# A change to a kernel

A Trainium2 kernel in raw Bass. Each change is traced through the code before it is run; then its result is given, and at the end why.

## The inputs

From the reference program:

~~~python
kernel_name = 'mk_decoder_postln_d2_seqx_r8_4d0361'
~~~

The reference program's inputs, by name, type and shape:

~~~text
x: float32 [4, 256, 128]
ctx_1024: float32 [4, 256, 128]
L0_attn_Wq: float32 [128, 1024]
L0_attn_bq: float32 [1024]
L0_attn_Wk: float32 [128, 1024]
L0_attn_bk: float32 [1024]
L0_attn_Wv: float32 [128, 1024]
L0_attn_bv: float32 [1024]
L0_attn_Wo: float32 [1024, 128]
L0_attn_bo: float32 [128]
L0_xattn_Wq: float32 [128, 1024]
L0_xattn_Wkv: float32 [128, 2048]
L0_xattn_Wo: float32 [1024, 128]
L0_xattn_null_kv: float32 [2, 64]
L0_xattn_q_scale: float32 [64]
L0_xattn_k_scale: float32 [64]
L0_xattn_ln_in_g: float32 [128]
L0_xattn_ln_in_b: float32 [128]
L0_xattn_ln_ctx_g: float32 [128]
L0_xattn_ln_ctx_b: float32 [128]
L0_xattn_ln_out_g: float32 [128]
L0_xattn_ln_out_b: float32 [128]
L0_ffn_ln1_g: float32 [128]
L0_ffn_ln1_b: float32 [128]
L0_ffn_ln2_g: float32 [128]
L0_ffn_ln2_b: float32 [128]
L0_ffn_Wq: float32 [128, 128]
L0_ffn_bq: float32 [128]
L0_ffn_Wk: float32 [128, 128]
L0_ffn_bk: float32 [128]
L0_ffn_Wv: float32 [128, 128]
L0_ffn_bv: float32 [128]
L0_ffn_Wp: float32 [128, 128]
L0_ffn_bp: float32 [128]
L0_ffn_gate_W: float32 [128, 8]
L0_ffn_gate_b: float32 [8]
L0_ffn_exp_W1: float32 [8, 128, 512]
L0_ffn_exp_b1: float32 [8, 512]
L0_ffn_exp_W2: float32 [8, 512, 128]
L0_ffn_exp_b2: float32 [8, 128]
L1_attn_Wq: float32 [128, 128]
L1_attn_bq: float32 [128]
L1_attn_Wk: float32 [128, 128]
L1_attn_bk: float32 [128]
L1_attn_Wv: float32 [128, 128]
L1_attn_bv: float32 [128]
L1_ffn_w1_w: float32 [512, 128]
L1_ffn_w1_s: float32 [512]
L1_ffn_w2_w: float32 [512, 128]
L1_ffn_w2_s: float32 [512]
L1_ffn_h1_w: float32 [512, 512]
L1_ffn_h1_s: float32 [512]
L1_ffn_h2_w: float32 [512, 512]
L1_ffn_h2_s: float32 [512]
L1_ffn_w3_w: float32 [128, 512]
L1_ffn_w3_s: float32 [128]
~~~

## The kernel

This version passes the check below. Parts that the changes do not touch are left out, as marked.

~~~python
from contextlib import ExitStack
import concourse.bass as bass
from concourse import mybir
F32 = mybir.dt.float32
BF16 = mybir.dt.bfloat16
I32 = mybir.dt.int32
U32 = mybir.dt.uint32
ALU = mybir.AluOpType
ACT = mybir.ActivationFunctionType
AX = mybir.AxisListType
B, S, D = 4, 256, 128
P = 128
NC = B * S // P
CB = S // P
H, A = 16, 64
PAIRS = H // 2
HD = D // H
E, FF = 8, 4 * D
# ... lines 19 to 47 left out
    def step(self, ins):
        self.done(ins)
        self.eng.wait_ge(self.sem, self.n)
def decoder(nc, t):
    ctx = ExitStack()
    with ctx:
        def sb(name, shape, dt=F32):
            return ctx.enter_context(nc.sbuf_tensor(name, shape, dt))
        def sem(name):
            return ctx.enter_context(nc.semaphore(name))
        RING = 4
        ring = ctx.enter_context(nc.psum_tensor("ring", [P, RING, 512], F32))
        ptb = ctx.enter_context(nc.psum_tensor("ptb", [P, CB, 512], F32))
        obank = ctx.enter_context(nc.psum_tensor("obank", [P, 512], F32))
        misc = ctx.enter_context(nc.psum_tensor("misc", [P, 512], F32))
# ... lines 63 to 66 left out
        ident = sb("ident", [P, P])
        CONSTS = [-0.5, LN_EPS, float(A) ** 0.5, -float(A) ** 0.5]
        const = sb("const", [P, len(CONSTS), 64])
        C_wq, C_wk, C_wv, C_wp = [sb("C_w" + n, [P, D]) for n in "qkvp"]
        M_gw, M_b2 = sb("M_gw", [P, E]), sb("M_b2", [E, D])
# ... lines 72 to 74 left out
        def col(name, i=0, lo=0, hi=P):
            o = COLS[name][0] + i
            return cols[lo:hi, o:o + 1]
# ... lines 78 to 86 left out
        xn_all = sb("xn_all", [P, NC * P])
        hat = sb("hat", [P, NC, D])
# ... lines 89 to 94 left out
        def take(shape):
            lo, n = taken[0], 1
            for d in shape[1:]:
                n *= d
            taken[0] += n
            assert taken[0] <= ARENA
            names = "abcd"[:len(shape) - 1]
            return arena[0:shape[0], lo:lo + n].rearrange(f"p ({' '.join(names)}) -> p {' '.join(names)}",
                                                          **dict(zip(names, shape[1:])))
# ... lines 104 to 107 left out
        ksq, qsq = take([P, CB * H, A]), take([P, PAIRS, S])
        ktok = [take([P, CB, H * A]) for i in range(2)]
        qT_all = [take([P, PAIRS, S]) for i in range(2)]
        vtok = [take([P, CB, H * A]) for i in range(2)]
# ... lines 112 to 118 stand in the diff
        ssn = take([P, 2, 8 * PAIRS])
        rqt = take([P, 4 * PAIRS])
        negmax, sums, rsum, prq, nrq, snr, mins, pn, pnarg = [take([P, 2, PAIRS, CB, 2]) for i in range(9)]
# ... lines 122 to 128 left out
        loadN = sem("loadN")
# ... lines 130 to 142 left out
        NP = 2 * B * PAIRS
# ... lines 144 to 148 left out
        for bb in range(2 * B):
            s0, b, cross = PAIRS * bb, bb % B, bb >= B
# ... lines 151 to 183 left out
        cst, ring_done, ring_free = sem("cst"), sem("ring_done"), sem("ring_free")
        misc_done, misc_free = sem("misc_done"), sem("misc_free")
        max_ready, norm_done, ssn_ready = sem("max_ready"), sem("norm_done"), sem("ssn_ready")
        load_first, bo_added = sem("load_first"), sem("bo_added")
        pt_done, pt_free, o_done, o_free = sem("pt_done"), sem("pt_free"), sem("o_done"), sem("o_free")
# ... lines 189 to 194 left out
        null_ss, null_pow, null_ready, consts_ready = sem("null_ss"), sem("null_pow"), sem("null_ready"), sem("consts_ready")
        wide_dve, wide_pool = sem("wide_dve"), sem("wide_pool")
        def pool_ln(pool, ch, n, dst, src):
# ... lines 198 to 201 left out
            for c in range(CB):
                ins = nc.gpsimd.tensor_scalar(dst[:, c, :], src[:, c, :], lmv[:, i, c, 0:1], lrs[:, i, c:c + 1], ALU.subtract, ALU.mult)
            return ins
        G = 4
# ... lines 206 to 217 stand in the diff
        qTc, kTc = take([P, 2, S]), take([P, 2, S])
        kzn = take([P, 2, G, S])
        vtn = take([P, 2, CB, H, VW])
        oT4 = [take([P, S]) for i in range(2)]
        pr = take([P, PR, G, SW])
        prT = [take([P, G, CB, S]) for i in range(2)]
        oN, oTn = take([P, 2, CB, D]), take([P, 2, S])
        nmax, nrs = take([P, NGR, 8]), take([P, NGR, 8])
        x1 = take([P, 2, CB, D])
        lmv2, lve2, lrs2 = take([P, B, CB, 2]), take([P, B, CB]), take([P, B, CB])
# ... lines 228 to 237 left out
        wT = take([E, NC * P])
        FIRST = -3
        C_AT = NP + 2
        CSTEPS = NGR + CT + 6
        c_extras = {s: [] for s in range(FIRST, CSTEPS)}
# ... lines 243 to 276 stand in the diff
        steps = []
        for u in range(U):
            steps.append(("mid", u, 0))
            if u:
                steps.append(("out", u - 1, 0))
# ... lines 282 to 286 left out
        before = {e: [] for e in steps + [("end", 0, 0)]}
# ... lines 288 to 346 left out
        with nc.Block() as block:
            @block.sync
            def _(sp):
# ... lines 350 to 368 left out
                for dst, src in [(D_w[:, :], t["D_w"]), (ctxT[:, :, :], t["ctxT"].rearrange("b p s -> p b s")),
                                 (F_w1[:, :], t["F_w1"]), (F_w2[:, :], t["F_w2"]), (F_h1[:, :, :], t["F_h1"]),
                                 (F_h2[:, :, :], t["F_h2"]), (F_w3[:, :, :], t["F_w3"])]:
                    sp.dma_start(dst, src).then_inc(loadF, 16)
# ... lines 373 to 378 left out
            @block.scalar
            def _(act):
                act.dma_start(cols[:, :], t["cols"]).then_inc(loadC, 16)
# ... lines 382 to 389 stand in the diff
                        for r in range(G):
                            if r % 2 == 0:
                                act.wait_ge(c_max, 2 * s + r // 2 + 1)
                            nc.scalar.activation(pr[:, s % PR, r, 0:P], ring[:, r, 0:P], ACT.Exp, bias=nmax[:, s, r:r + 1], scale=-1.0)
                            nc.scalar.activation(pr[:, s % PR, r, P:SW], ring[:, r, P:SW], ACT.Exp, bias=nmax[:, s, G + r:G + r + 1],
                                                 scale=-1.0).then_inc(c_ring_free, 1)
                    if CT <= s < NGR + CT:
                        g = s - CT
                        n = TU * g + 2
                        act.wait_ge(c_pt_done, n + 1)
                        if g >= 2:
                            act.wait_ge(c_o_done, g - 1)
                        nc.scalar.copy(prT[g % 2][:, 2:4, :, P:S].rearrange("p h k q -> p (h k) q"),
                                       ptb[:, n % 2, :].rearrange("p (h q) -> p h q", q=P)).then_inc(c_pt_act, 1)
                    if CT < s <= NGR + CT:
# ... lines 405 to 431 stand in the diff
                        if kind == "gate":
                            act.wait_ge(gap_ready, hf + 1)
                            nc.scalar.activation(e2[:, HT * hf:HT * hf + HT], gap[:, HT * hf:HT * hf + HT], ACT.Exp).then_inc(e2_ready, 1)
                        elif kind == "mix":
                            act.wait_ge(d_arg, hf + 1)
                            t0, t1 = [HB * k * (HB * k + 1) // 2 for k in (hf, hf + 1)]
                            nc.scalar.activation(sc[:, t0:t1, :], sc[:, t0:t1, :], ACT.Exp, scale=float(HD) ** -0.5).then_inc(d_exp, 1)
# ... lines 439 to 457 left out
                    elif kind in ("hid1", "hid2"):
                        n = t_ring_at[kind, u, i]
                        dst, s = (f_b, "F_h1") if kind == "hid1" else (f_a, "F_h2")
                        act.wait_ge(t_ring_done, n + 1)
                        nc.scalar.activation(dst[:, u, i, :], ring[:, n % RING, :], ACT.Gelu, scale=col(s, i)).then_inc(t_ring_free, 1)
                for s in range(STEPS):
# ... lines 464 to 467 left out
                    if TL + 2 <= s < NP + TL + 2:
# ... lines 469 to 471 left out
                        if bb >= 2 and q == 0:
                            act.wait_ge(misc_done, misc_at["out", bb - 2, CB - 1] + 1)
                        if bb < B:
                            nc.scalar.activation(oT[bb % 2][:, q, :], obank[:, 0:S], ACT.Identity, bias=col("A_bv", q)).then_inc(o_free, 1)
                        else:
                            nc.scalar.copy(oT[bb % 2][:, q, :], obank[:, 0:S]).then_inc(o_free, 1)
                    if s < NP:
                        q = s % PAIRS
# ... lines 480 to 493 stand in the diff
                            act.wait_ge(misc_done, misc_at[e] + 1)
                            nc.scalar.copy(pnT[:, :], misc[0:H, 0:S]).then_inc(misc_free, 1)
                    if 1 <= s <= NP:
                        g = s - 1
                        bb, q = g // PAIRS, g % PAIRS
                        i = bb % 2
                        act.wait_ge(max_ready, g + 1)
                        if g >= 4:
# ... lines 502 to 511 stand in the diff
                    for e in ring_extras[s]:
                        kind, b, r = e
                        src = ring[:, ring_at[e] % RING, :]
                        act.wait_ge(ring_done, ring_at[e] + 1)
                        c, hf = r // 2, r % 2
                        if kind == "V":
                            if b >= 2 and r == 0:
                                act.wait_ge(o_done, PAIRS * (b - 1))
                            nc.scalar.copy(vtok[b % 2][:, c, hf * 512:(hf + 1) * 512], src).then_inc(ring_free, 1)
# ... lines 521 to 544 left out
            def _(pe):
                def ring_bank(key):
                    n = ring_at[key]
                    if n >= RING:
                        pe.wait_ge(ring_free, n - RING + 1)
                    return ring[:, n % RING, :]
                def misc_bank(key):
                    if misc_at[key]:
                        pe.wait_ge(misc_free, misc_at[key])
                pe.wait_ge(load_first, 48)
                def t_bank(key):
                    n = t_ring_at[key]
                    if n >= RING:
                        pe.wait_ge(t_ring_free, n - RING + 1)
# ... lines 559 to 564 stand in the diff
                        pe.wait_ge(kz_pool, 2 * b + q // 2 + 1)
                        if s == 0:
                            pe.wait_ge(ring_free, len(ring_at))
                        for c, cols_c in enumerate((slice(0, P), slice(P, SW))):
                            for r in range(G):
                                if s >= 1 and c == 0:
                                    pe.wait_ge(c_ring_free, G * (s - 1) + r + 1)
                                lanes = slice(RG * r, RG * (r + 1))
                                nc.tensor.matmul(ring[:, r, cols_c], qTc[lanes, b % 2, c * P:(c + 1) * P], kzn[lanes, b % 2, q, 0:(c + 1) * P],
                                                 start=c == 0, stop=c == 1, skip_group_check=True)
                        for r in range(G):
# ... lines 576 to 604 stand in the diff
                        pe.wait_ge(c_pt_free, 2 * (g + 1))
                        pe.wait_ge(c_pt_act, g + 1)
# ... lines 607 to 613 stand in the diff
                            for j in range(G):
# ... lines 615 to 652 stand in the diff
                        if f not in x_at:
                            continue
# ... lines 655 to 661 stand in the diff
                            pe.wait_ge(wts_ready, hf + 1)
                            for j in range(HT):
                                ins = nc.tensor.transpose(bank[0:E, j * P:(j + 1) * P], wts[:, HT * hf + j, :], ident[:, :])
# ... lines 665 to 720 left out
                    elif kind in ("hid1", "hid2"):
                        hf = u
                        w, src = (F_h1, f_a) if kind == "hid1" else (F_h2, f_b)
# ... lines 724 to 745 left out
                for s in range(STEPS):
                    if s < NP:
# ... lines 748 to 754 left out
                        if bb < B:
                            xb = xTa[:, bb * S:(bb + 1) * S]
                            nc.tensor.matmul(misc[:, 0:S], A_wq[:, q * P:(q + 1) * P], xb, start=True, stop=True)
                            ins = nc.tensor.matmul(misc[:, S:2 * S], A_wk[:, q * P:(q + 1) * P], xb, start=True, stop=True)
                        else:
                            if q == 0:
                                pe.wait_ge(khat_ready, 4 * (bb - B + 1))
                            for c in range(CB):
                                ins = nc.tensor.transpose(misc[:, c * P:(c + 1) * P], ktok[bb % 2][:, c, q * P:(q + 1) * P], ident[:, :])
                        ins.then_inc(misc_done, 1)
                    if 1 <= s <= NP:
                        g = s - 1
# ... lines 767 to 775 stand in the diff
                            misc_bank(e)
                            pe.wait_ge(pnt_ready, b + 1)
                            for c in range(CB):
                                ins = nc.tensor.transpose(misc[0:H, c * P:(c + 1) * P], pnt[:, c, :], ident[:, :])
                            ins.then_inc(misc_done, 1)
# ... lines 781 to 793 left out
                        elif kind in ("X", "CX"):
                            misc_bank(e)
                            pe.wait_ge(xhat_ready if kind == "X" else c_hat_ready, b + 1)
                            for c in range(CB):
                                ins = nc.tensor.transpose(misc[:, c * P:(c + 1) * P], xhat[:, c, :], ident[:, :])
                            ins.then_inc(misc_done, 1)
                        elif kind == "C":
                            misc_bank(e)
                            pe.wait_ge(chat, 4 * b + 4)
                            for i in range(4):
                                ins = nc.tensor.transpose(misc[:, i * P:(i + 1) * P], hat[:, 4 * b + i, :], ident[:, :])
# ... lines 805 to 811 stand in the diff
                            ins.then_inc(misc_done, 1)
                    if TL <= s < NP + TL:
                        g = s - TL
# ... lines 815 to 817 left out
                        for c in range(CB):
                            if g >= 1:
                                pe.wait_ge(pt_free, CB * (g - 1) + c + 1)
# ... lines 821 to 851 left out
                    for e in ring_extras[s]:
                        kind, b, r = e
                        c, hf = r // 2, r % 2
                        if kind == "V":
                            pe.wait_ge(loadW["A_wv" if b < B else "B_wkv"], 16)
                            j = (b % B) * CB + c
                            src = (xTa if b < B else cn_all)[:, j * P:(j + 1) * P]
# ... lines 859 to 883 left out
                    tail_step(step)
            @block.vector
            def _(dve):
# ... lines 887 to 895 stand in the diff
                lns = [0]
                def ln_begin(src):
                    i = lns[0] % 2
                    for c in range(CB):
                        ins = nc.vector.bn_stats(lst[:, c, :], src[:, c, :])
# ... lines 901 to 905 left out
                c_ch = Chain(dve, c_dve_steps)
# ... lines 907 to 950 left out
                def mix(hf):
                    dve.wait_ge(d_exp, hf + 1)
                    i0, i1 = HB * hf, HB * hf + HB
# ... lines 954 to 972 left out
                    t_ch.step(nc.vector.tensor_tensor(xh, att[:, i0:i1, :].rearrange("p i (c d) -> p (i c) d", c=CB), xh, ALU.add))
                def narrow_step(s):
                    if 0 <= s < NGR:
                        for r in (0, 2):
# ... lines 977 to 1017 stand in the diff
                                                    rowb("C_bp", CB), ALU.add).then_inc(misc_free, 1)
                            dve.wait_ge(misc_free, misc_at[e] + 1)
                            c_ch.step(nc.vector.tensor_tensor(x1[:, b % 2, :, :], y[:, :, :], xb, ALU.add))
                            nc.vector.tensor_tensor(xb, x1[:, b % 2, :, :], xb, ALU.add)
# ... lines 1022 to 1024 left out
                            for c in range(CB):
                                ins = nc.vector.bn_aggr(lmv2[:, b, c, :], st[:, c, :])
                            ins.then_inc(c_var, 1)
                        elif kind == "X2":
                            nc.vector.tensor_scalar(xn_all[:, b * S:(b + 1) * S], misc[:, 0:S], col("C_ln2_g"), col("C_ln2_b"), ALU.mult,
                                                    ALU.add).then_inc(misc_free, 1)
# ... lines 1031 to 1036 stand in the diff
                        xh = x_res[:, HT * hf:HT * hf + HT, :]
                        if f in x_at:
                            if kind == "gate1":
# ... lines 1040 to 1095 left out
                for s in range(STEPS):
# ... lines 1097 to 1105 left out
                    if norm:
# ... lines 1107 to 1109 left out
                        dve.wait_ge(ring_free, ring_at["S", g, CB - 1] + 1)
# ... lines 1111 to 1114 left out
                    if top_:
                        g1 = s - 1
                        b1, q1 = g1 // PAIRS, g1 % PAIRS
                        i1 = b1 % 2
# ... lines 1119 to 1130 stand in the diff
                            reduced = ch.mark(ins)
                    if norm and bb >= B:
                        ch.after(summed)
                        inverted = ch.mark(nc.vector.reciprocal(rsum[:, i, q, :, :], sums[:, i, q, :, :]))
# ... lines 1135 to 1161 left out
                    for e in misc_extras[s]:
# ... lines 1163 to 1174 left out
                        elif kind in ("X", "CX"):
                            gain, bias = ("B_in_g", "B_in_b") if kind == "X" else ("C_ln1_g", "C_ln1_b")
# ... lines 1177 to 1186 left out
                    for e in dve_extras[s]:
                        kind, b = e
                        xb = x_res[:, CB * (b % B):CB * (b % B) + CB, :]
# ... lines 1190 to 1198 left out
                            nc.vector.tensor_scalar(col("C_bq"), col("C_bq"), -float(HD) ** -0.5, None, ALU.mult)
# ... lines 1200 to 1240 left out
            def _(pool):
# ... lines 1242 to 1271 left out
                c_ch = Chain(pool, c_pool_steps)
# ... lines 1273 to 1276 left out
                def narrow_step(s):
                    if s == FIRST:
                        c_ch.step(nc.gpsimd.memset(vtn[:, :, :, :, HD:], 0.0))
                        nc.gpsimd.memset(vtn[:, :, :, :, HD], 1.0).then_inc(c_ones, 1)
                    if -1 <= s < NGR - 1 and (s + 1) % NG == 0:
                        b = (s + 1) // NG
                        pool.wait_ge(misc_free, misc_at["QK", b] + 1)
                        if b >= 2:
                            pool.wait_ge(c_ring_done, G * NG * (b - 1))
# ... lines 1286 to 1292 stand in the diff
                            nc.gpsimd.tensor_tensor(lrs2[:, b, :], lve2[:, b, :], half[:, 0:CB], ALU.pow).then_inc(c_rstd, 1)
                def tail_step(step):
                    for f in before[step]:
# ... lines 1296 to 1300 left out
                for s in range(STEPS):
                    for kind, b, r in misc_extras[s]:
                        if kind == "out" and r == CB - 1:
                            xb = x_res[:, CB * (b % B):CB * (b % B) + CB, :]
# ... lines 1305 to 1312 left out
                    for kind, b in dve_extras[s]:
# ... lines 1314 to 1324 left out
                        if kind in ("xnorm", "cnorm", "norm2"):
                            xb = x_res[:, CB * (b % B):CB * (b % B) + CB, :]
# ... lines 1327 to 1399 left out
~~~

## The check

Each version is built for the chip and then run in the instruction-level simulator with its race detector on. The run must end, and the outputs must be finite and agree with the reference within bounds. A version can fail by a data race, a semaphore race, a deadlock, NaN or inf, wrong values, a read of memory that it has not written, or a refusal by the build. The simulator fills memory that was never written with NaN and refuses most reads of bytes that still belong to an earlier tile.

## Change 1, to the kernel above

~~~diff
--- before.py
+++ after.py
@@ -112,7 +112,7 @@
         B_wo = take([P, PAIRS, D])
         kss, krn = take([P, CB * H]), take([P, CB * H])
         qT = [take([P, S]) for i in range(2)]
-        kz = [take([P, 2, S]) for i in range(2)]
+        kT = [take([P, S]) for i in range(2)]
         probs = [take([P, CB, 2, S]) for i in range(4)]
         probsT = [take([P, 2, CB, S]) for i in range(2)]
         oT = [take([P, PAIRS, S]) for i in range(2)]
@@ -206,12 +206,11 @@
         NG = H // G
         NGR = B * NG
         CT = 1
-        tiles = [(range(0, 4), 0), (range(0, 2), 1), (range(2, 4), 1)]
         PR = 3
         VW = 32
         RG = P // G
         SW = P + S
-        TU = len(tiles)
+        TU = 3
         loadF = sem("loadF")
         loadE = [sem(f"loadE{e}") for e in range(E)]
         taken[0] = 0
@@ -243,34 +242,44 @@
         c_dve = {s: [] for s in range(FIRST, CSTEPS)}
         for b in range(B):
             s0 = NG * b
-            c_extras[s0 - (3 if b < B - 1 else 2)].insert(0, ("QK", b))
-            c_extras[s0 - 1].insert(0, ("V", b))
+            late = int(b < B - 1)
+            c_extras[s0 - 2 - late].append(("QK", b))
+            c_extras[s0 - 2].append(("V", b))
             c_extras[s0 + NG + CT + 2].append(("OT", b))
             c_extras[s0 + NG + CT + 3].append(("OUT", b))
             c_dve[s0 + NG + CT + 4].append(("hat", b))
+        for b in range(B):
             late = int(b < B - 1)
-            c_extras[s0 + NG + CT + 4 + late].append(("X2", b))
-            c_extras[s0 + NG + CT + 5 + late].append(("GATE", b))
-        (c_ring_done, c_ring_free, c_max, c_pt_done, c_pt_free, c_pt_act, c_o_done, c_o_free, c_ot_done, c_ot_free, c_ones, kz_pool,
+            c_extras[NG * b + NG + CT + 4 + late].append(("X2", b))
+            c_extras[NG * b + NG + CT + 5 + late].append(("GATE", b))
+        c_first = {s: [e for e in c_extras[s] if e[0] in ("QK", "V", "OT")] for s in c_extras}
+        c_then = {s: [e for e in c_extras[s] if e[0] in ("OUT", "X2", "GATE")] for s in c_extras}
+        (c_ring_done, c_ring_free, c_max, c_pt_done, c_pt_free, c_pt_act, c_o_done, c_o_free, c_ones, kz_pool,
          c_var, c_rstd, c_xhat, c_dve_steps, c_pool_steps) = map(sem, [
-             "c_ring_done", "c_ring_free", "c_max", "c_pt_done", "c_pt_free", "c_pt_act", "c_o_done", "c_o_free", "c_ot_done", "c_ot_free", "c_ones",
-             "kz_pool", "c_var", "c_rstd", "c_xhat", "c_dve_steps", "c_pool_steps"])
+             "c_ring_done", "c_ring_free", "c_max", "c_pt_done", "c_pt_free", "c_pt_act", "c_o_done", "c_o_free", "c_ones", "kz_pool",
+              "c_var", "c_rstd", "c_xhat", "c_dve_steps", "c_pool_steps"])
         ring_at, misc_at = {}, {}
+        def count_narrow(s):
+            for e in c_first[s]:
+                misc_at[e] = len(misc_at)
+            if 0 <= s - CT - 2 < NGR:
+                misc_at["tr", s - CT - 2] = len(misc_at)
+            for e in c_then[s]:
+                misc_at[e] = len(misc_at)
         for s in range(STEPS):
             if s < NP:
                 misc_at["pair", s] = len(misc_at)
             if 1 <= s <= NP:
-                for c in range(CB):
-                    ring_at["S", s - 1, c] = len(ring_at)
+                for h in range(2):
+                    ring_at["S", s - 1, h] = len(ring_at)
             for e in misc_extras[s]:
                 misc_at[e] = len(misc_at)
             for e in ring_extras[s]:
                 ring_at[e] = len(ring_at)
-            for e in c_extras.get(s - C_AT, []):
-                misc_at[e] = len(misc_at)
+            if s - C_AT >= FIRST:
+                count_narrow(s - C_AT)
         for s in range(STEPS - C_AT, CSTEPS):
-            for e in c_extras[s]:
-                misc_at[e] = len(misc_at)
+            count_narrow(s)
         U = 2 * E
         HT = NC // 2
         HB = B // 2
@@ -382,8 +391,25 @@
                 act.dma_start(A_wk[:, 0:2 * P], t["A_wk"][:, 0:2 * P]).then_inc(load_first, 16)
                 act.wait_ge(cst, 3)
                 nc.scalar.activation(scrap[:, :], const[:, 0, 0:1], ACT.Exp)
-                act.wait_ge(consts_ready, 2)
+                act.wait_ge(consts_ready, 1)
                 def narrow_step(s):
+                    for e in c_first[s]:
+                        kind, b = e
+                        act.wait_ge(misc_done, misc_at[e] + 1)
+                        if kind == "QK":
+                            if b >= 2:
+                                act.wait_ge(kz_pool, 2 * (b - 1))
+                            nc.scalar.activation(kTc[:, b % 2, :], misc[:, S:2 * S], ACT.Identity, bias=col("C_bk"))
+                            ins = nc.scalar.activation(qTc[:, b % 2, :], misc[:, 0:S], ACT.Identity, bias=col("C_bq"),
+                                                       scale=-float(HD) ** -0.5)
+                        elif kind == "V":
+                            act.wait_ge(c_ones, 1)
+                            if b >= 2:
+                                act.wait_ge(c_o_done, NG * (b - 1))
+                            ins = nc.scalar.copy(vtn[:, b % 2, :, :, 0:HD], misc[:, 0:S].rearrange("p (c h d) -> p c h d", c=CB, d=HD))
+                        else:
+                            ins = nc.scalar.activation(oTn[:, b % 2, :], misc[:, 0:S], ACT.Identity, bias=col("C_bv"))
+                        ins.then_inc(misc_free, 1)
                     if 0 <= s < NGR:
                         if s >= PR:
                             act.wait_ge(c_pt_done, TU * (s - PR + 1))
@@ -405,27 +431,8 @@
                         g = s - CT - 1
                         act.wait_ge(c_o_done, g + 1)
                         if g >= 2:
-                            act.wait_ge(c_ot_done, g - 1)
+                            act.wait_ge(misc_done, misc_at["tr", g - 2] + 1)
                         nc.scalar.copy(oT4[g % 2][:, :], obank[:, 0:S]).then_inc(c_o_free, 1)
-                    for e in c_extras[s]:
-                        kind, b = e
-                        if kind in ("QK", "V", "OT"):
-                            act.wait_ge(misc_done, misc_at[e] + 1)
-                        if kind == "QK":
-                            if b >= 2:
-                                act.wait_ge(kz_pool, 2 * (b - 1))
-                            nc.scalar.activation(kTc[:, b % 2, :], misc[:, S:2 * S], ACT.Identity, bias=col("C_bk"))
-                            ins = nc.scalar.activation(qTc[:, b % 2, :], misc[:, 0:S], ACT.Identity, bias=col("C_bq"),
-                                                       scale=-float(HD) ** -0.5)
-                        elif kind == "V":
-                            act.wait_ge(c_ones, 1)
-                            if b >= 2:
-                                act.wait_ge(c_o_done, NG * (b - 1))
-                            ins = nc.scalar.copy(vtn[:, b % 2, :, :, 0:HD], misc[:, 0:S].rearrange("p (c h d) -> p c h d", c=CB, d=HD))
-                        elif kind == "OT":
-                            ins = nc.scalar.activation(oTn[:, b % 2, :], misc[:, 0:S], ACT.Identity, bias=col("C_bv"))
-                        if kind in ("QK", "V", "OT"):
-                            ins.then_inc(misc_free, 1)
                 def tail_step(step):
                     for f in before[step]:
                         kind, hf, i = f
@@ -480,14 +487,11 @@
                         act.wait_ge(misc_done, misc_at["pair", s] + 1)
                         if s >= 2:
                             act.wait_ge(ring_done, ring_at["S", s - 2, 1] + 1)
-                        lo, hi = slice(0, A), slice(A, P)
                         if s < B * PAIRS:
                             nc.scalar.activation(qT[s % 2][:, :], misc[:, 0:S], ACT.Identity, bias=col("A_bq", q), scale=-float(A) ** -0.5)
-                            nc.scalar.activation(kz[s % 2][lo, 0, :], misc[lo, S:2 * S], ACT.Identity, bias=col("A_bk", q, 0, A))
-                            ins = nc.scalar.activation(kz[s % 2][hi, 1, :], misc[hi, S:2 * S], ACT.Identity, bias=col("A_bk", q, A, P))
+                            ins = nc.scalar.activation(kT[s % 2][:, :], misc[:, S:2 * S], ACT.Identity, bias=col("A_bk", q))
                         else:
-                            nc.scalar.copy(kz[s % 2][lo, 0, :], misc[lo, 0:S])
-                            ins = nc.scalar.copy(kz[s % 2][hi, 1, :], misc[hi, 0:S])
+                            ins = nc.scalar.copy(kT[s % 2][:, :], misc[:, 0:S])
                         ins.then_inc(misc_free, 1)
                     for e in misc_extras[s]:
                         if e[0] == "pnT":
@@ -502,10 +506,10 @@
                             act.wait_ge(pt_done, CB * (g - 3))
                         if bb >= B:
                             nc.scalar.activation(pn[:, i, q, :, :], pnarg[:, i, q, :, :], ACT.Exp)
-                        for c in range(CB):
-                            for h in range(2):
+                        for h in range(2):
+                            for c in range(CB):
                                 ins = nc.scalar.activation(
-                                    probs[g % 4][:, c, h, :], ring[:, ring_at["S", g, c] % RING, h * S:(h + 1) * S], ACT.Exp,
+                                    probs[g % 4][:, c, h, :], ring[:, ring_at["S", g, h] % RING, c * S:(c + 1) * S], ACT.Exp,
                                     bias=negmax[:, i, q, c, h:h + 1], scale=-1.0 if bb < B else nrq[:, i, q, c, h:h + 1],
                                     accum_out=sums[:, i, q, c, h:h + 1])
                             ins.then_inc(ring_free, 1)
@@ -559,6 +563,52 @@
                     else:
                         pe.wait_ge(c_ring_free, G * NGR)
                     return ring[:, n % RING, :]
+                def narrow_tiles(g, u):
+                    n = TU * g + u
+                    if u == 0:
+                        pe.wait_ge(c_ring_free, G * (g + 1))
+                    if g == 0 and u < 2:
+                        pe.wait_ge(pt_free, CB * NP)
+                    elif u == 1:
+                        pe.wait_ge(c_pt_act, g)
+                    else:
+                        pe.wait_ge(c_pt_free, 2 * g + u // 2)
+                    for k in range(4):
+                        r, lo = (k, 0) if u == 0 else (2 * (u - 1) + k // 2, P + k % 2 * P)
+                        ins = nc.tensor.transpose(ptb[:, n % 2, k * P:(k + 1) * P], pr[:, g % PR, r, lo:lo + P], ident[:, :])
+                    ins.then_inc(c_pt_done, 1)
+                def narrow_extra(e, s):
+                    kind, b = e
+                    if misc_at[e]:
+                        pe.wait_ge(misc_free, misc_at[e])
+                    xb = xn_all[:, b * S:(b + 1) * S]
+                    if s == FIRST:
+                        pe.wait_ge(loadN, 96)
+                    if kind == "QK":
+                        nc.tensor.matmul(misc[:, 0:S], C_wq[:, :], xb, start=True, stop=True)
+                        ins = nc.tensor.matmul(misc[:, S:2 * S], C_wk[:, :], xb, start=True, stop=True)
+                    for c in range(CB):
+                        xc = xn_all[:, b * S + c * P:b * S + (c + 1) * P]
+                        out = misc[:, c * P:(c + 1) * P]
+                        if kind == "V":
+                            ins = nc.tensor.matmul(out, xc, C_wv[:, :], start=True, stop=True)
+                        elif kind == "OT":
+                            if c == 0:
+                                pe.wait_ge(misc_free, misc_at["tr", NG * (b + 1) - 1] + 1)
+                            ins = nc.tensor.transpose(out, oN[:, b % 2, c, :], ident[:, :])
+                        elif kind == "OUT":
+                            if c == 0:
+                                pe.wait_ge(misc_free, misc_at["OT", b] + 1)
+                            ins = nc.tensor.matmul(out, oTn[:, b % 2, c * P:(c + 1) * P], C_wp[:, :], start=True, stop=True)
+                        elif kind == "X2":
+                            if c == 0:
+                                pe.wait_ge(c_xhat, b + 1)
+                            ins = nc.tensor.transpose(out, hat[:, CB * b + c, :], ident[:, :])
+                        elif kind == "GATE":
+                            if c == 0:
+                                pe.wait_ge(misc_free, misc_at["X2", b] + 1)
+                            ins = nc.tensor.matmul(misc[:, c * E:(c + 1) * E], xc, M_gw[:, :], start=True, stop=True)
+                    ins.then_inc(misc_done, 1)
                 def narrow_step(s):
                     if 0 <= s < NGR:
                         b, q = s // NG, s % NG
@@ -576,29 +626,8 @@
                             nc.tensor.matmul(ring[:, r, :].rearrange("p (x k) -> p x k", k=P)[:, 0:3:2, :], identb[:, :],
                                              causal[:, :].unsqueeze(1).broadcast_to([P, 2, P]), start=False, stop=True,
                                              skip_group_check=True).then_inc(c_ring_done, 1)
-                    for u, (heads, c) in enumerate(tiles):
-                        if CT <= s < NGR + CT:
-                            g = s - CT
-                            n = TU * g + u
-                            if u == 0:
-                                pe.wait_ge(c_ring_free, G * (g + 1))
-                            if g == 0 and u < 2:
-                                pe.wait_ge(pt_free, CB * NP)
-                            elif u == 1:
-                                pe.wait_ge(c_pt_act, g)
-                            else:
-                                pe.wait_ge(c_pt_free, 2 * g + u // 2)
-                            for k in range(4):
-                                r, kc = (k, 0) if c == 0 else (heads[k // 2], k % 2)
-                                lo = c * P + kc * P
-                                ins = nc.tensor.transpose(ptb[:, n % 2, k * P:(k + 1) * P], pr[:, g % PR, r, lo:lo + P], ident[:, :])
-                            ins.then_inc(c_pt_done, 1)
-                        if u == 0 and CT + 1 < s <= NGR + CT + 1:
-                            g = s - CT - 2
-                            pe.wait_ge(c_o_free, g + 1)
-                            for c in range(CB):
-                                ins = nc.tensor.transpose(obank[:, S + c * P:S + (c + 1) * P], oT4[g % 2][:, c * P:(c + 1) * P], ident[:, :])
-                            ins.then_inc(c_ot_done, 1)
+                    for e in c_first[s]:
+                        narrow_extra(e, s)
                     if CT < s <= NGR + CT:
                         g = s - CT - 1
                         b, q = g // NG, g % NG
@@ -607,7 +636,7 @@
                         pe.wait_ge(misc_free, misc_at["V", b] + 1)
                         pe.wait_ge(c_ones, 1)
                         if g >= 1:
-                            pe.wait_ge(c_ot_free, g)
+                            pe.wait_ge(c_o_free, g)
                         else:
                             pe.wait_ge(o_free, NP)
                         for kc in range(CB):
@@ -615,38 +644,20 @@
                                 ins = nc.tensor.matmul(obank[VW * j:VW * j + VW, kc * P:S], vtn[:, b % 2, kc, G * j + q, :],
                                                        prT[g % 2][:, j, kc, kc * P:S], start=kc == 0, stop=True, skip_group_check=True)
                         ins.then_inc(c_o_done, 1)
-                    for e in c_extras[s]:
-                        kind, b = e
-                        if misc_at[e]:
-                            pe.wait_ge(misc_free, misc_at[e])
-                        xb = xn_all[:, b * S:(b + 1) * S]
-                        if s == FIRST:
-                            pe.wait_ge(loadN, 96)
-                        if kind == "QK":
-                            nc.tensor.matmul(misc[:, 0:S], C_wq[:, :], xb, start=True, stop=True)
-                            ins = nc.tensor.matmul(misc[:, S:2 * S], C_wk[:, :], xb, start=True, stop=True)
+                    if 0 <= s - CT - 2 < NGR:
+                        g = s - CT - 2
+                        pe.wait_ge(c_o_free, g + 1)
+                        pe.wait_ge(misc_free, misc_at["tr", g])
                         for c in range(CB):
-                            xc = xn_all[:, b * S + c * P:b * S + (c + 1) * P]
-                            out = misc[:, c * P:(c + 1) * P]
-                            if kind == "V":
-                                ins = nc.tensor.matmul(out, xc, C_wv[:, :], start=True, stop=True)
-                            elif kind == "OT":
-                                if c == 0:
-                                    pe.wait_ge(c_ot_free, NG * (b + 1))
-                                ins = nc.tensor.transpose(out, oN[:, b % 2, c, :], ident[:, :])
-                            elif kind == "OUT":
-                                if c == 0:
-                                    pe.wait_ge(misc_free, misc_at["OT", b] + 1)
-                                ins = nc.tensor.matmul(out, oTn[:, b % 2, c * P:(c + 1) * P], C_wp[:, :], start=True, stop=True)
-                            elif kind == "X2":
-                                if c == 0:
-                                    pe.wait_ge(c_xhat, b + 1)
-                                ins = nc.tensor.transpose(out, hat[:, CB * b + c, :], ident[:, :])
-                            elif kind == "GATE":
-                                if c == 0:
-                                    pe.wait_ge(misc_free, misc_at["X2", b] + 1)
-                                ins = nc.tensor.matmul(misc[:, c * E:(c + 1) * E], xc, M_gw[:, :], start=True, stop=True)
+                            ins = nc.tensor.transpose(misc[:, c * P:(c + 1) * P], oT4[g % 2][:, c * P:(c + 1) * P], ident[:, :])
                         ins.then_inc(misc_done, 1)
+                    if CT <= s < NGR + CT:
+                        narrow_tiles(s - CT, 0)
+                        narrow_tiles(s - CT, 1)
+                    for e in c_then[s]:
+                        narrow_extra(e, s)
+                    if CT <= s < NGR + CT:
+                        narrow_tiles(s - CT, 2)
                 def tail_step(step):
                     for f in before[step]:
                         kind, hf, i = f
@@ -655,7 +666,7 @@
                         if x_at[f] >= 2:
                             pe.wait_ge(x_free, x_at[f] - 1)
                         else:
-                            pe.wait_ge(c_ot_free, NGR)
+                            pe.wait_ge(c_o_free, NGR)
                             pe.wait_ge(misc_free, len(misc_at))
                         bank = xbank(f)
                         if kind == "wT":
@@ -767,9 +778,13 @@
                         bb, q = g // PAIRS, g % PAIRS
                         pe.wait_ge(misc_free, misc_at["pair", g] + 1)
                         qs = qT[g % 2][:, :] if bb < B else qT_all[bb % 2][:, q, :]
+                        banks = [ring_bank(("S", g, h)) for h in range(2)]
                         for c in range(CB):
-                            nc.tensor.matmul(ring_bank(("S", g, c)), qs[:, c * P:(c + 1) * P], kz[g % 2][:, :, :], start=True,
-                                             stop=True).then_inc(ring_done, 1)
+                            for h, rows_h in enumerate((slice(0, A), slice(A, P))):
+                                ins = nc.tensor.matmul(banks[h][:, c * S:(c + 1) * S], qs[rows_h, c * P:(c + 1) * P], kT[g % 2][rows_h, :],
+                                                       start=True, stop=True)
+                                if c == CB - 1:
+                                    ins.then_inc(ring_done, 1)
                     for e in misc_extras[s]:
                         kind, b, r = e
                         if kind == "pnT":
@@ -805,7 +820,7 @@
                             ins.then_inc(misc_done, 1)
                         elif kind == "NV":
                             misc_bank(e)
-                            pe.wait_ge(consts_ready, 3)
+                            pe.wait_ge(consts_ready, 2)
                             pe.wait_ge(loadW["B_wo"], 16)
                             for q in range(PAIRS):
                                 ins = nc.tensor.matmul(misc[0:H, 0:D], nvz[:, q, :], B_wo[:, q, :], start=q == 0, stop=q == PAIRS - 1)
@@ -887,9 +902,6 @@
                 ch = Chain(dve, wide_dve)
                 dve.wait_ge(loadC, 16)
                 nc.vector.tensor_scalar(cols[:, 0:PAIRS], cols[:, 0:PAIRS], -float(A) ** -0.5, None, ALU.mult).then_inc(consts_ready, 1)
-                for i in range(2):
-                    ins = nc.vector.memset(kz[i][:, :, :], 0.0)
-                ins.then_inc(consts_ready, 1)
                 ch.step(nc.vector.memset(blk[:, :], 0.0))
                 nc.vector.memset(blk[0:A, 0:1], 1.0)
                 nc.vector.memset(blk[A:P, 1:2], 1.0)
@@ -977,41 +989,29 @@
                             dve.wait_ge(c_ring_done, G * s + r + 2)
                             nc.vector.tensor_reduce(nmax[:, s, r:r + 2], ring[:, r:r + 2, 0:P], AX.X, ALU.min)
                             nc.vector.tensor_reduce(nmax[:, s, G + r:G + r + 2], ring[:, r:r + 2, P:SW], AX.X, ALU.min).then_inc(c_max, 1)
-                    for u, (heads, c) in enumerate(tiles):
-                        if CT <= s < NGR + CT and u < 2:
-                            g = s - CT
-                            if g >= 2 and u == 0:
-                                dve.wait_ge(c_o_done, g - 1)
+                    if 0 <= s - CT - 2 < NGR:
+                        g = s - CT - 2
+                        b, q = g // NG, g % NG
+                        prod4 = misc[:, 0:S].rearrange("p (c h v) -> p c h v", c=CB, v=VW)
+                        rs = nrs[:, g, :].rearrange("p (c h) -> p c h", c=CB)
+                        dve.wait_ge(misc_done, misc_at["tr", g] + 1)
+                        c_ch.step(nc.vector.reciprocal(rs, prod4[:, :, :, HD]))
+                        if b >= 2 and q == 0:
+                            dve.wait_ge(misc_done, misc_at["OT", b - 2] + 1)
+                        nc.vector.tensor_tensor(oN[:, b % 2, :, :].rearrange("p c (h j d) -> p c h j d", j=G, d=HD)[:, :, :, q, :],
+                                                prod4[:, :, :, 0:HD], rs.unsqueeze(3).broadcast_to([P, CB, G, HD]), ALU.mult)\
+                            .then_inc(misc_free, 1)
+                    if CT <= s < NGR + CT:
+                        g = s - CT
+                        if g >= 2:
+                            dve.wait_ge(c_o_done, g - 1)
+                        for u, dst in enumerate((prT[g % 2][:, :, 0, 0:P], prT[g % 2][:, 0:2, :, P:S].rearrange("p h k q -> p (h k) q"))):
                             n = TU * g + u
                             dve.wait_ge(c_pt_done, n + 1)
-                            src = ptb[:, n % 2, :].rearrange("p (h q) -> p h q", q=P)
-                            if c == 0:
-                                dst = prT[g % 2][:, :, 0, 0:P]
-                            else:
-                                dst = prT[g % 2][:, 0:2, :, P:S].rearrange("p h k q -> p (h k) q")
-                            nc.vector.tensor_copy(dst, src).then_inc(c_pt_free, 1)
-                        if u == 0 and CT + 1 < s <= NGR + CT + 1:
-                            g = s - CT - 2
-                            b, q = g // NG, g % NG
-                            prod4 = obank[:, S:2 * S].rearrange("p (c h v) -> p c h v", c=CB, v=VW)
-                            rs = nrs[:, g, :].rearrange("p (c h) -> p c h", c=CB)
-                            dve.wait_ge(c_ot_done, g + 1)
-                            c_ch.step(nc.vector.reciprocal(rs, prod4[:, :, :, HD]))
-                            if b >= 2 and q == 0:
-                                dve.wait_ge(misc_done, misc_at["OT", b - 2] + 1)
-                            nc.vector.tensor_tensor(oN[:, b % 2, :, :].rearrange("p c (h j d) -> p c h j d", j=G, d=HD)[:, :, :, q, :],
-                                                    prod4[:, :, :, 0:HD], rs.unsqueeze(3).broadcast_to([P, CB, G, HD]), ALU.mult)\
-                                .then_inc(c_ot_free, 1)
-                    for kind, b in c_dve[s]:
-                        dve.wait_ge(c_rstd, b + 1)
-                        for c in range(CB):
-                            ins = nc.vector.tensor_scalar(hat[:, CB * b + c, :], x1[:, b % 2, c, :], lmv2[:, b, c, 0:1], lrs2[:, b, c:c + 1],
-                                                          ALU.subtract, ALU.mult)
-                        ins.then_inc(c_xhat, 1)
-                    for e in c_extras[s]:
+                            nc.vector.tensor_copy(dst, ptb[:, n % 2, :].rearrange("p (h q) -> p h q", q=P)).then_inc(c_pt_free, 1)
+                    for e in c_then[s]:
                         kind, b = e
-                        if kind in ("OUT", "X2", "GATE"):
-                            dve.wait_ge(misc_done, misc_at[e] + 1)
+                        dve.wait_ge(misc_done, misc_at[e] + 1)
                         xb = x_res[:, CB * b:CB * b + CB, :]
                         if kind == "OUT":
                             nc.vector.tensor_tensor(y[:, :, :], misc[:, 0:CB * D].rearrange("p (c d) -> p c d", c=CB),
@@ -1031,6 +1031,12 @@
                         elif kind == "GATE":
                             nc.vector.tensor_tensor(logits[:, CB * b:CB * b + CB, :], misc[:, 0:CB * E].rearrange("p (c e) -> p c e", c=CB),
                                                     rowb("M_gb", CB), ALU.add).then_inc(misc_free, 1)
+                    for kind, b in c_dve[s]:
+                        dve.wait_ge(c_rstd, b + 1)
+                        for c in range(CB):
+                            ins = nc.vector.tensor_scalar(hat[:, CB * b + c, :], x1[:, b % 2, c, :], lmv2[:, b, c, 0:1], lrs2[:, b, c:c + 1],
+                                                          ALU.subtract, ALU.mult)
+                        ins.then_inc(c_xhat, 1)
                 def tail_step(step):
                     for f in before[step]:
                         kind, hf, i = f
@@ -1119,12 +1125,13 @@
                         dve.wait_ge(ring_done, ring_at["S", g1, CB - 1] + 1)
                         r = ring_at["S", g1, 0] % RING
                         dst = negmax if b1 < B else mins
-                        if r + CB <= RING:
-                            ins = nc.vector.tensor_reduce(dst[:, i1, q1, :, :], ring[:, r:r + CB, :].rearrange("p c (h k) -> p c h k", h=2), AX.X, ALU.min)
+                        if r + 2 <= RING:
+                            ins = nc.vector.tensor_reduce(dst[:, i1, q1, :, :].rearrange("p c h -> p h c"),
+                                                          ring[:, r:r + 2, :].rearrange("p h (c k) -> p h c k", c=CB), AX.X, ALU.min)
                         else:
-                            for c in range(CB):
-                                r = ring_at["S", g1, c] % RING
-                                ins = nc.vector.tensor_reduce(dst[:, i1, q1, c, :], ring[:, r, :].rearrange("p (h k) -> p h k", h=2), AX.X, ALU.min)
+                            for h in range(2):
+                                r = ring_at["S", g1, h] % RING
+                                ins = nc.vector.tensor_reduce(dst[:, i1, q1, :, h], ring[:, r, :].rearrange("p (c k) -> p c k", c=CB), AX.X, ALU.min)
                         if b1 < B:
                             ins.then_inc(max_ready, 1)
                         else:
@@ -1286,7 +1293,7 @@
                         for j in (0, 2):
                             nc.gpsimd.tensor_tensor(kzn[:, b % 2, j:j + 2, :], kTc[:, b % 2, :].unsqueeze(1).broadcast_to([P, 2, S]),
                                                     gmask[:, j:j + 2].unsqueeze(2).broadcast_to([P, 2, S]), ALU.mult).then_inc(kz_pool, 1)
-                    for kind, b in c_extras[s]:
+                    for kind, b in c_then[s]:
                         if kind == "OUT":
                             pool.wait_ge(c_var, b + 1)
                             c_ch.step(nc.gpsimd.tensor_tensor(lve2[:, b, :], lmv2[:, b, :, 1], const[:, 1, 0:CB], ALU.add))
~~~

### Trace

1. The hunks, in order.
   - `kz` pair [P,2,S] becomes `kT` pair [P,S] in the arena.
   - `tiles` goes and `TU = 3` stays as a number.
   - Schedule: V moves to `s0 - 2`. QK, X2 and GATE are re-appended. `c_first`/`c_then` split each step, and `count_narrow` numbers `misc` as first, `tr`, then. `c_ot_done`/`c_ot_free` go.
   - Scores: `ring_at["S", g, h]` is now indexed per head.
   - ACT: `consts_ready` 1, `c_first` handled at the head of the step, a `tr` wait before the `oT4` copy, one `kT` write, exp order h then c.
   - PE: helpers `narrow_tiles` and `narrow_extra`, transposes of `oT4` moved from `obank` to `misc`, tail wait `c_o_free`, K=64 score matmuls, NV wait 2.
   - DVE: kz memset removed, `tr` read from `misc`, `c_then` ahead of `c_dve`, min reduces over h then c.
   - Pool: loops over `c_then`.

2. Does the arena shift put a wide buffer under a narrow one? The pair shrinks from 1024 to 512 floats, so later wide takes move down 512. From `taken[0] = 0`, the narrow takes through `lrs2` end at 512+512+2048+2048+512+4608+4096+512+512+256+512+32 = 16160 floats. Printed wide takes before `kT` are 4096 (ksq, qsq) + 4096 + 4096 + 4096 + 1024 + 64 + 512 = 17984, plus whatever lines 104 to 107 take. Everything that moved lies above the printed narrow buffers. Takes in lines 228 to 237, and the waits of the loads into them, are left out.

3. Are the zeros of `kz` still needed? The score matmul now contracts only `rows_h`, 0:64 or 64:128, for both `qs` and `kT`. ACT writes all 128 rows of `kT` before the `misc_free` that PE waits on. No unwritten byte is read.

4. Do the two row tiles meet in a bank? The order is (c0,h0), (c0,h1), (c1,h0)+inc, (c1,h1)+inc. Head h always goes to `banks[h]`. The Trainium skill's PSUM page warns against different row tiles in one bank, and here the banks differ. Each has `start=True` on its own 256 columns and nothing accumulates, so clearing the bits loses nothing. Matmuls complete in order, so each `ring_done` count covers both halves of its bank.

5. Is the score layout consistent? DVE views `ring` as p h c k and writes `dst` as p h c. With slot 3 first, the else branch writes `[:, i1, q1, :, h]`. ACT reads bank h, columns c*S, with bias `negmax[..., c, h]` into `probs[:, c, h, :]`. All name the same pair. `ring_at["S", g, CB - 1]` is index 1, still the last bank.

6. `consts_ready`: the column scaling gives 1 and the removed memset gave 2. The waits fall 2 to 1 and 3 to 2. The remaining increment stands in left-out lines.

7. `misc` in the narrow part: PE issues c_first, `tr`, then c_then, as `count_narrow` numbers them. Each writer waits `misc_free` for its own index, so increments from ACT (QK, V, OT) and DVE (tr, OUT, X2, GATE) alternate strictly. At step 10, QK(3), V(3), tr 7, X2(0) are consecutive.

8. `ptb` and `obank`. Tile n=3g follows (g-1,1), closed by `c_pt_free` 2g. Tile 3g+1 follows (g-1,2), closed by `c_pt_act` g. Tile 3g+2 follows (g,0), closed by 2g+1. `obank` has one reader, ACT, and group g waits `c_o_free` g. `oT4[g % 2]` is rewritten after `misc_done` of tr g-2. At step 6, V(2) waits `c_o_done` 4, given by PE at step 5. These orders hold.

9. Do cross-engine waits inside a step form a cycle? In a middle step, 7: ACT takes OT(0), DVE takes tr 4, PE continues to tile 2, and ACT copies it. PE's OT(0) needs tr 3, freed at step 6. Step 8: OUT(0) needs OT(0)'s free from step 7. No cycle here.

10. Now hat against X2. `c_dve[s0 + NG + CT + 4]` puts hat(b) at 4b+9: 9, 13, 17, 21. X2(b) is at `NG * b + NG + CT + 4 + late`, which is 10, 14, 18 for b = 0, 1, 2. For b = 3, `late` is 0 and X2(3) is at 12+4+1+4 = 21. Hat(3) and X2(3) share step 21.

11. DVE order at step 21: s is past NGR, tr would be g = 18 and not below 16, and there are no tile copies. Next comes `for e in c_then[s]`, with `dve.wait_ge(misc_done, misc_at[e] + 1)` for X2(3). Only after that loop comes `for kind, b in c_dve[s]`, whose last instruction does `ins.then_inc(c_xhat, 1)`. In the old order the hat loop stood ahead of this wait.

12. PE at step 21 reaches `narrow_extra(("X2", 3), 21)`: `if c == 0: pe.wait_ge(c_xhat, b + 1)`, a wait for 4. Increments so far are hat(0), hat(1), hat(2), so the value is 3. The `misc_done` increment for X2(3) follows that wait and its transposes. DVE waits for this increment, while PE waits for the `c_xhat` that DVE gives later in its own stream.

13. Could another engine lift either semaphore? The printed code increments `c_xhat` only in DVE's hat loop. No other PE instruction raises `misc_done` in the meantime, since PE's stream is held. Pool supplies `c_rstd` from OUT(3) at step 20 and so is no obstacle, but DVE never reaches the `c_rstd` wait. The cycle closes on every schedule.

14. Would steps 9, 13 and 17 have stuck too? At 9 there is no `c_then` entry for b = 0 that needs hat(0); X2(0) is a step later. The same holds for 1 and 2, so the run gets as far as the last batch.

15. Weighing: score layout, row tiles, the `misc` transposes and the ring accounting hold in the printed lines. Arena users and constants in left-out lines remain a small doubt. The certain fault is the wait cycle between DVE and PE at narrow step 21, so the forecast is that the run stops there without ending.

Verdict before the run: it deadlocks (chance of passing: 3 in 100).

### Result

The version deadlocked.

~~~text
DeadlockException: Deadlock detected!
simulate(): machine quiescent with 28 timeline(s) still parked — deadlock:
  core 0 I-104: parked on SemWait { wait: SyncWait { sync_type: semaphore, id: 174, ant_name: Some("t_hat"), wait_mode: sem_ge_imm, wait_value: Some(26), wait_reg: None }, receive_overhead_ns: 0 }
  core 0 I-1417: parked on SemWait { wait: SyncWait { sync_type: semaphore, id: 168, ant_name: Some("out_done"), wait_mode: sem_ge_imm, wait_value: Some(3), wait_reg: None }, receive_overhead_ns: 4 }
  core 0 I-4920: parked on SemWait { wait: SyncWait { sync_type: semaphore, id: 163, ant_name: Some("c_xhat"), wait_mode: sem_ge_imm, wait_value: Some(4), wait_reg: None }, receive_overhead_ns: 29 }
  core 0 I-7359: parked on SemWait { wait: SyncWait { sync_type: semaphore, id: 114, ant_name: Some("misc_done"), wait_mode: sem_ge_imm, wait_value: Some(134), wait_reg: None }, receive_overhead_ns: 7 }
[cut]
~~~

## Trying a fix

Step 12 found it: `c_xhat` parked at 4 is PE before X2(3); the `misc_done` wait for 134 is likely DVE's X2(3) wait, as its index rests on left-out extras. A repair must run hat(3) before that wait; swapping the two loops leaves the schedule alone.

~~~diff
--- before.py
+++ after.py
@@ -1010,4 +1010,10 @@
                             dve.wait_ge(c_pt_done, n + 1)
                             nc.vector.tensor_copy(dst, ptb[:, n % 2, :].rearrange("p (h q) -> p h q", q=P)).then_inc(c_pt_free, 1)
+                    for kind, b in c_dve[s]:
+                        dve.wait_ge(c_rstd, b + 1)
+                        for c in range(CB):
+                            ins = nc.vector.tensor_scalar(hat[:, CB * b + c, :], x1[:, b % 2, c, :], lmv2[:, b, c, 0:1], lrs2[:, b, c:c + 1],
+                                                          ALU.subtract, ALU.mult)
+                        ins.then_inc(c_xhat, 1)
                     for e in c_then[s]:
                         kind, b = e
@@ -1032,10 +1038,4 @@
                             nc.vector.tensor_tensor(logits[:, CB * b:CB * b + CB, :], misc[:, 0:CB * E].rearrange("p (c e) -> p c e", c=CB),
                                                     rowb("M_gb", CB), ALU.add).then_inc(misc_free, 1)
-                    for kind, b in c_dve[s]:
-                        dve.wait_ge(c_rstd, b + 1)
-                        for c in range(CB):
-                            ins = nc.vector.tensor_scalar(hat[:, CB * b + c, :], x1[:, b % 2, c, :], lmv2[:, b, c, 0:1], lrs2[:, b, c:c + 1],
-                                                          ALU.subtract, ALU.mult)
-                        ins.then_inc(c_xhat, 1)
                 def tail_step(step):
                     for f in before[step]:
~~~

At step 21 DVE now needs only `c_rstd` 4, which Pool gives after OUT(3) at step 20, so hat(3) raises `c_xhat` to 4 and PE can issue X2(3). Steps 9, 13 and 17 have an empty `c_then`, so their order is unchanged, and no semaphore count or buffer size moves. The remaining risk is a second fault in the tail or in left-out arena and `consts_ready` lines, which the stop could have hidden. Chance of passing: 88 in 100.

The patched version passed the check.

The run bears out the forecast: with the hat loop ahead of `c_then`, the simulator reaches the end and the outputs agree. The patch cures the fault. It gives up only the loop order of the change, and DVE's instruction order differs only at step 21, since `c_then` is empty at steps 9, 13 and 17. The guess that the `misc_done` wait is DVE's rested on left-out extras, and the pass agrees with it without proving it. The patched version was not run on a chip.

## Why change 1 failed

The rule comes from the code: DVE issues in stream order, so an increment placed after a wait cannot meet it, directly or through PE.

The kernel before the change had the same shared step for hat(3) and X2(3), protected by the `c_dve` loop standing ahead of the `c_extras` loop. A chip would hang too (not run): the Trainium skill's page on debugging hangs names unsatisfiable semaphore waits as a cause.

The trace in hindsight. Steps 10 to 12 decided it: the last batch has no step between hat and X2, and with the `c_dve` loop moved behind the `c_then` loop the two waits face each other. Step 14 is borne out by the message: a wait for 4 means that the first three batches got past theirs.

The sums in step 2, 16160 and 17984, recount.

Steps 2 and 6 rested on left-out lines for later arena users and the remaining `consts_ready` increment. The patched version's pass shows no fault from either in the simulator, since it keeps those lines. It likewise agrees with steps 4, 5, 7 and 8 there, not on a chip.

In step 7 the words "alternate strictly" do not hold as written: at step 10 ACT frees both QK(3) and V(3), and DVE then frees both tr 7 and X2(0). What holds is that each writer's wait on `misc_free` keeps these increments in the order of the indices.

To carry over. When a step's loops are regrouped on one engine, list for each item the step of its producer and consumer, last batch included where an offset such as `late` changes. Where both fall in one step, check that the increment precedes the wait that depends on it through another engine.
